# A change to a kernel

A Trainium2 kernel in raw Bass. Each change is traced through the code before it is run; then its result is given, and at the end why.

## The inputs

From the reference program:

~~~python
kernel_name = 'mk_gnn_preln_d4_gnn_r8_35d8ca'
~~~

The reference program's inputs, by name, type and shape:

~~~text
x: float32 [12500, 64]
src: int32 [212500]
dst: int32 [212500]
edge_attr_32: float32 [212500, 32]
L0_gnn_Wh: float32 [4, 64, 64]
L0_gnn_weight: float32 [256, 64]
L1_gnn_W: float32 [64, 128]
L1_gnn_b: float32 [64]
L2_gnn_W1: float32 [64, 128]
L2_gnn_as1: float32 [8, 16]
L2_gnn_ad1: float32 [8, 16]
L2_gnn_b1: float32 [128]
L2_gnn_W2: float32 [128, 128]
L2_gnn_as2: float32 [8, 16]
L2_gnn_ad2: float32 [8, 16]
L2_gnn_b2: float32 [128]
L2_gnn_W3: float32 [128, 64]
L2_gnn_as3: float32 [1, 64]
L2_gnn_ad3: float32 [1, 64]
L2_gnn_b3: float32 [64]
L2_gnn_Wp: float32 [64, 64]
L2_gnn_bp: float32 [64]
L3_gnn_u: float32 [64]
L3_gnn_W1a: float32 [96, 128]
L3_gnn_b1a: float32 [128]
L3_gnn_W1b: float32 [128, 128]
L3_gnn_b1b: float32 [128]
L3_gnn_W1c: float32 [128, 64]
L3_gnn_b1c: float32 [64]
L3_gnn_W2a: float32 [129, 128]
L3_gnn_b2a: float32 [128]
L3_gnn_W2b: float32 [128, 64]
L3_gnn_b2b: float32 [64]
~~~

## The kernel

This version passes the check below. Parts that the changes do not touch are left out, as marked.

~~~python
from contextlib import ExitStack
import numpy as np
import concourse.bass as bass
from concourse import mybir
F32 = mybir.dt.float32
BF16 = mybir.dt.bfloat16
I32 = mybir.dt.int32
ALU = mybir.AluOpType
ACT = mybir.ActivationFunctionType
AX = mybir.AxisListType
P = 128
N = 12500
# ... lines 13 to 15 left out
NT = -(-N // P)
NP = NT * P
GT = 16
GROUP = GT * P
NG = -(-E // (4 * GROUP)) * 4
IT = NG // 2
T = NG * GT
EP = T * P
TB = T // P
HEADS, CH = 8, 16
H0 = 4
BIG = 1.0e38
# ... lines 28 to 31 left out
QUADS = GT // QT
BANK = 512
CHUNK = NT // 7
CHUNKS = [slice(t, t + CHUNK) for t in range(0, NT, CHUNK)]
G4 = range(4)
B2 = range(2)
TURNS = NG // len(G4)
REAL = [min(GT, max(0, -(-E // P) - ((TURNS - 1) * len(G4) + k) * GT)) for k in G4]
assert T % P == 0 and QT * DE == P and NT % CHUNK == 0 and N < P * P
class Tally:
    def __init__(self, ph, name, per_turn=0, inc=1, ahead=0):
        self.sem, self.per_turn, self.inc, self.ahead = ph.sem(name), per_turn, inc, ahead
    def at(self, it, n):
        return it * (self.per_turn * self.inc) + (n * self.inc + self.ahead)
# ... lines 46 to 51 left out
class Phase:
# ... lines 53 to 57 left out
    def sb(self, name, shape, dt=F32):
        return self.stack.enter_context(self.nc.sbuf_tensor(f"{self.name}_{name}", shape, dt))
    def ps(self, name, shape, dt=F32):
        return self.stack.enter_context(self.nc.psum_tensor(f"{self.name}_{name}", shape, dt))
# ... lines 62 to 68 left out
    def run(self, sync=None, gpsimd=None, scalar=None, tensor=None, vector=None, keep=False, when=None):
# ... lines 70 to 88 left out
def scatter(e, table, index, rows, bound=None):
    kw = {} if bound is None else dict(bounds_check=bound, oob_is_err=False)
    return e.indirect_dma_start(table, bass.IndirectOffsetOnAxis(ap=index, axis=0), rows, None, **kw)
def over(ap, n):
    return ap.unsqueeze(len(ap.shape)).to_broadcast([*ap.shape, n])
# ... lines 94 to 106 left out
    buf, turn = k % len(G4), k // len(G4)
# ... lines 108 to 122 left out
def by_head(a, heads):
    return a.rearrange("p t (h c) -> p t h c", h=heads)
class Kernel:
    def __init__(self, nc, ins, out):
        self.nc, self.ins, self.out = nc, ins, out
        self.top = ExitStack()
    def sb(self, name, shape, dt=F32):
        return self.top.enter_context(self.nc.sbuf_tensor(name, shape, dt))
# ... lines 131 to 135 left out
        self.ident = self.sb("ident", [P, P])
# ... lines 137 to 153 left out
        ph = Phase(self.nc, "const")
        iota_i = ph.sb("iota_i", [P, P], I32)
        part_i = ph.sb("part_i", [P, 1], I32)
        filled, numbered = (ph.sem(k) for k in ("filled", "numbered"))
# ... lines 158 to 174 left out
        ph.run(gpsimd=gpsimd, vector=vector)
# ... lines 176 to 182 left out
        both = ph.ps("d_ps", [P, BANK])
        ps, off_ps = both[:, 0:P], both[:, P:P + 1]
        loaded = [Tally(ph, f"d_loaded{k}", 1, 16) for k in B2]
# ... lines 186 to 188 left out
        summed = Tally(ph, "d_summed", 2 * QUADS, ahead=2)
        set_up, opened, scanned, offsets, ve = (ph.sem(k) for k in ("d_set_up", "d_opened", "d_scanned", "d_offsets", "d_ve"))
# ... lines 191 to 240 left out
        ph = Phase(self.nc, "e0")
        U = len(G4) * QUADS
        source, out_v = by_group(self.pairs_d), by_group(out)
        ends_v = last.rearrange("a (g t) c -> g a t c", t=GT)
        rows = self.edge_rows
        key = [ph.sb(f"key{k}", [P, GT]) for k in G4]
        got = [ph.sb(f"got{k}", [P, GT, D]) for k in G4]
        equal = [ph.sb(f"equal{k}", [P, GT, P]) for k in B2]
        outs = [ph.sb(f"outs{k}", [P, GT, D]) for k in B2]
        ps_key = [ph.ps(f"ps_key{k}", [P, QT, P]) for k in B2]
        ps_sum = [ph.ps(f"ps_sum{k}", [P, QT, P]) for k in B2]
        loaded = [Tally(ph, f"loaded{k}", 1, 16) for k in G4]
        gathered = [Tally(ph, f"gathered{k}", 1, 16 * GT) for k in G4]
        stored = [Tally(ph, f"stored{k}", 2, 48, ahead=16) for k in B2]
        keyed = Tally(ph, "keyed", len(G4))
        spread = Tally(ph, "spread", U)
        equaled = Tally(ph, "equaled", U, ahead=2)
        summed = Tally(ph, "summed", U, ahead=U)
# ... lines 259 to 276 left out
        equal_b = [ph.sb(f"equal_b{k}", [P, GT, P], BF16) for k in B2]
# ... lines 278 to 301 left out
        ve, scanned, offsets, tables_made, tables_out, tables_in = (
            ph.sem(k) for k in ("ve", "scanned", "offsets", "tables_made", "tables_out", "tables_in"))
# ... lines 304 to 311 left out
        def at(q):
            return q // QUADS, slice((q % QUADS) * QT, (q % QUADS + 1) * QT)
# ... lines 314 to 521 left out
            def sums(it, q):
                k, tiles = at(q)
                e.wait_ge(gathered[k].sem, arrived(gathered, it, k))
                e.wait_ge(equaled.sem, equaled.at(it, q + 1))
                e.wait_ge(copied.sem, copied.at(it, q - 1))
                for i in range(QT):
                    t = tiles.start + i
                    last_i = e.matmul(ps_sum[q % 2][:, i, 0:D], equal[k % 2][:, t, :], got[k][:, t, :], start=True, stop=True)
                last_i.then_inc(summed.sem, 1)
# ... lines 531 to 551 left out
        ph.run(sync=sync, gpsimd=gpsimd, vector=vector, scalar=scalar, tensor=tensor)
    def sort(self):
        ph = Phase(self.nc, "sort0")
# ... lines 555 to 574 left out
        U = 2 * GT
        loaded = [Tally(ph, f"loaded{k}", 1, 48) for k in B2]
        ints = Tally(ph, "ints", 4)
        split = Tally(ph, "split", 2)
        filled = Tally(ph, "filled", 2, ahead=2)
# ... lines 580 to 731 left out
        ph.run(sync=sync, vector=vector, tensor=tensor, scalar=scalar, gpsimd=gpsimd, when=self.unsorted)
    def sort_rows(self):
        ph = Phase(self.nc, "sort1")
        n4 = len(G4)
        U = n4 * QUADS
# ... lines 737 to 742 left out
        value = [ph.sb(f"value{k}", [P, GT, 3 * D], BF16) for k in G4]
        rows = [ph.sb(f"rows{k}", [P, GT, 1 + D]) for k in G4]
# ... lines 745 to 748 left out
        before = ph.sb("before", [P, QT, P])
# ... lines 750 to 760 left out
        loaded = [Tally(ph, f"loaded{k}", 1, 16) for k in G4]
        brought = [Tally(ph, f"brought{k}", 1, 32) for k in G4]
# ... lines 763 to 781 left out
        spread = SpreadStarts(self, ph, 1, self.own_rows, self.values1, "own")
        def at(q):
            k, i = divmod(q, QUADS)
            return k, range(i * QT, (i + 1) * QT)
# ... lines 786 to 972 left out
        ph.run(sync=sync, vector=vector, tensor=tensor, scalar=scalar, gpsimd=gpsimd)
        self.own_kept.stack.close()
    def carried_pass(self, values, out, last):
        ph = Phase(self.nc, "e1")
# ... lines 977 to 980 left out
        n4 = len(G4)
        U = n4 * QUADS
        CUTS = 8
        rows_v, values_v, out_v = by_group(self.sorted_rows), by_group(values), by_group(out)
        ends_v = last.rearrange("a (g t) c -> g a t c", t=GT)
        rows = [ph.sb(f"rows{k}", [P, GT, 1 + D]) for k in G4]
        value = [ph.sb(f"value{k}", [P, GT, 3 * D], BF16) for k in G4]
        equal = [ph.sb(f"equal{k}", [P, QT, P], BF16) for k in range(U)]
        cut = [ph.sb(f"cut{k}", [P, 3, QT, D], BF16) for k in range(CUTS)]
        rest = [ph.sb(f"rest{k}", [P, QT, D]) for k in G4]
        outs = [ph.sb(f"outs{k}", [P, GT, D]) for k in G4]
# ... lines 992 to 994 left out
        loaded = [Tally(ph, f"loaded{k}", 1, 32) for k in G4]
        stored = [Tally(ph, f"stored{k}", 1, 48, ahead=48) for k in G4]
        spread = Tally(ph, "spread", U)
        equaled = Tally(ph, "equaled", U, ahead=n4)
        fills = Tally(ph, "fills", U, ahead=U)
        added = Tally(ph, "added", U, ahead=2)
# ... lines 1001 to 1006 left out
        summed = Tally(ph, "summed", U, ahead=U)
# ... lines 1008 to 1023 left out
        def sync(e):
# ... lines 1025 to 1042 left out
            with e.Fori(0, TURNS - 1) as it:
# ... lines 1044 to 1046 left out
            for k in G4:
                store(TURNS - 1, k)
            for k in G4:
                e.wait_ge(stored[k].sem, stored[k].at(0, TURNS))
        def tensor(e):
            def spread_keys(it, q):
                k, tiles, turn = place(q)
                if q % QUADS == 0:
                    e.wait_ge(loaded[k].sem, loaded[k].at(it, 1 + turn))
                e.wait_ge(equaled.sem, equaled.at(it, q + 1 - n4))
                for i in range(QT):
                    last_i = e.transpose(ps_key[q % 4][:, i, :], rows[k][:, tiles.start + i, 0:1].to_broadcast([P, P]), self.ident[:, :])
                last_i.then_inc(spread.sem, 1)
            def spread_rows(it, q):
                k, tiles, _ = place(q)
                e.wait_ge(equaled.sem, equaled.at(it, q + 1))
                e.wait_ge(added.sem, added.at(it, q - 1))
                for i in range(QT):
                    for a in range(3):
                        last_i = e.matmul(ps_fill[q % 2][:, i, 0:D], equal[q % U][:, i, :], value[k][:, tiles.start + i, a * D:(a + 1) * D],
                                          start=a == 0, stop=a == 2)
                last_i.then_inc(fills.sem, 1)
            def sums(it, q):
                e.wait_ge(cut_3.sem, cut_3.at(it, q + 1))
                e.wait_ge(copied.sem, copied.at(it, q - 1))
                for i in range(QT):
                    for a in range(3):
                        last_i = e.matmul(ps_sum[q % 2][:, i, 0:D], equal[q % U][:, i, :], cut[q % CUTS][:, a, i, :],
                                          start=a == 0, stop=a == 2)
                last_i.then_inc(summed.sem, 1)
            e.sem_inc(fills.sem, fills.ahead)
            e.sem_inc(summed.sem, summed.ahead)
            stepped(e, (8, spread_keys), (6, spread_rows), (0, sums))
        def vector(e):
            def compare(it, q):
                k, tiles, _ = place(q)
                e.wait_ge(spread.sem, spread.at(it, q + 1))
                e.wait_ge(summed.sem, summed.at(it, q + 1 - U))
                e.tensor_tensor(equal[q % U][:, :, :], ps_key[q % 4][:, :, :], over(rows[k][:, tiles, 0], P), ALU.is_equal).then_inc(equaled.sem, 1)
            def add(it, q):
                k, tiles, _ = place(q)
                e.wait_ge(fills.sem, fills.at(it, q + 1))
                e.tensor_tensor(rows[k][:, tiles, 1:], ps_fill[q % 2][:, :, 0:D], rows[k][:, tiles, 1:], ALU.add).then_inc(added.sem, 1)
            def even_rests(it, q):
                if q % 2 == 0:
# ... lines 1092 to 1094 left out
                    e.scalar_tensor_tensor(rest[q % 4][:, :, :], rows[k][:, tiles, 1:], 0.0, cut[q % CUTS][:, 0],
                                           ALU.max, ALU.subtract).then_inc(less_even.sem, 1)
# ... lines 1097 to 1099 left out
            e.sem_inc(added.sem, added.ahead)
# ... lines 1101 to 1103 left out
        def scalar(e):
            def first_part(it, q):
                k, tiles, _ = place(q)
                e.wait_ge(added.sem, added.at(it, q + 1))
                e.wait_ge(summed.sem, summed.at(it, q + 1 - CUTS))
                if q % 2:
                    e.wait_ge(cut_3.sem, cut_3.at(it, q + 1 - n4))
                    e.activation(rest[q % 4][:, :, :], rows[k][:, tiles, 1:], ACT.Relu).then_inc(relued.sem, 1)
                e.activation(cut[q % CUTS][:, 0], rows[k][:, tiles, 1:], ACT.Relu).then_inc(cut_1.sem, 1)
            def second_part(it, q):
                less = less_odd if q % 2 else less_even
                e.wait_ge(less.sem, less.at(it, q // 2 + 1))
                e.activation(cut[q % CUTS][:, 1], rest[q % 4][:, :, :], ACT.Copy).then_inc(cut_2.sem, 1)
            def copy_sums(it, q):
                k, tiles, _ = place(q)
                e.wait_ge(summed.sem, summed.at(it, q + 1))
                e.wait_ge(stored[k].sem, stored[k].at(it, 0))
                e.activation(outs[k][:, tiles, :], ps_sum[q % 2][:, :, 0:D], ACT.Copy).then_inc(copied.sem, 1)
# ... lines 1122 to 1126 left out
        def gpsimd(e):
            def odd_rests(it, q):
                if q % 2:
                    e.wait_ge(relued.sem, relued.at(it, q // 2 + 1))
                    e.wait_ge(cut_1.sem, cut_1.at(it, q + 1))
                    e.tensor_tensor(rest[q % 4][:, :, :], rest[q % 4][:, :, :], cut[q % CUTS][:, 0], ALU.subtract).then_inc(less_odd.sem, 1)
            def third_part(it, q):
                e.wait_ge(cut_2.sem, cut_2.at(it, q + 1))
                e.tensor_tensor(cut[q % CUTS][:, 2], rest[q % 4][:, :, :], cut[q % CUTS][:, 1], ALU.subtract).then_inc(cut_3.sem, 1)
            e.wait_ge(group_known, 1)
            tiles_in.gpsimd(e)
            e.sem_inc(cut_3.sem, cut_3.ahead)
            stepped(e, (3, odd_rests), (1, third_part))
        ph.run(sync=sync, tensor=tensor, vector=vector, scalar=scalar, gpsimd=gpsimd)
    def gat_pass(self, name, table, out, last, values, heads, ch):
        ph = Phase(self.nc, name)
        U = len(G4) * QUADS
        HF = heads * ch
        FG, FO = HF + heads, HF + 2 * heads
        source = by_group(self.pairs_d)
# ... lines 1147 to 1153 stand in the diff
        outs = [ph.sb(f"outs{k}", [P, GT, FO]) for k in B2]
        PW = 256 if FG > P else P
        ps_sum = [ph.ps(f"ps_sum{k}", [P, QT, PW]) for k in B2]
        loaded = [Tally(ph, f"loaded{k}", 1, 16) for k in G4]
# ... lines 1158 to 1164 stand in the diff
        turns = ph.sem("turns")
        value = [ph.sb(f"value{k}", [P, GT, HEADS]) for k in G4]
        values_v = by_group(values)
        W = GT * heads
# ... lines 1169 to 1196 stand in the diff
        def buf(k):
            return k % len(G4)
        def at(q):
            return q // QUADS, slice((q % QUADS) * QT, (q % QUADS + 1) * QT)
        def quad(k, i):
            return k * QUADS + i
        def by_tile(a):
            return a.rearrange("p (t h) -> p t h", h=heads)
        def sync(e):
            def bring_value(g, k):
                e.dma_start(value[k][:, :, :], values_v[g, :, :, :].rearrange("g p t c -> (g p) t c")).then_inc(loaded[k].sem, 16)
            def bring_equal(g, k):
                e.dma_start(equal_b[k][:, :, :], equal_v[g, :, :, :].rearrange("g p t c -> (g p) t c")).then_inc(brought[k].sem, 16)
            for k in G4:
                e.sem_inc(rows_in[k].sem, 16)
            for k in G4:
                bring_value(bass.ds(k, 1), k)
                bring_equal(bass.ds(k, 1), k)
# ... lines 1215 to 1228 stand in the diff
        def gpsimd(e):
            def group(it, k, tiles):
                e.wait_ge(rows_in[k].sem, rows_in[k].at(it, 1))
                for t in range(tiles):
                    if t % QT == 0:
                        e.wait_ge(summed.sem, summed.at(it, (k + 1) * QUADS - U + t // QT))
                        e.sem_inc(turns, 1)
                    gather(e, got[k][:, t, :], table[:, :], rows[k][:, t, 1:2]).then_inc(gathered[k].sem, 16)
            with e.Fori(0, TURNS - 1) as it:
                for k in G4:
# ... lines 1239 to 1252 stand in the diff
                t = tiles.start + i
                last_i = e.matmul(ps_sum[q % 2][:, i, 0:FG], equal[q % 4][:, i, :], got[k][:, t, :], start=True, stop=True)
            last_i.then_inc(summed.sem, 1)
        def act_copy(e, it, q):
            k, tiles = at(q)
            e.wait_ge(summed.sem, summed.at(it, q + 1))
            e.wait_ge(stored[k % 2].sem, stored[k % 2].at(it, k // 2))
            e.activation(outs[k % 2][:, tiles, 0:FG], ps_sum[q % 2][:, :, 0:FG], ACT.Copy).then_inc(copied.sem, 1)
            if q % QUADS == QUADS - 1:
                e.wait_ge(copied.sem, copied.at(it, q + 1))
                e.wait_ge(m_kept.sem, m_kept.at(it, k + 1))
                g = bass.ds(it * len(G4) + k, 1)
                e.dma_start(out_v[g, :, :, :].rearrange("g p t c -> (g p) t c"), outs[k % 2][:, :, :]).then_inc(stored[k % 2].sem, 16)
                for a in B2:
                    e.dma_start(ends_v[g, a, :, :], outs[k % 2][a * (P - 1):a * (P - 1) + 1, :, :]).then_inc(stored[k % 2].sem, 16)
        def pe_stage(e, it, new, mid, old):
# ... lines 1269 to 1348 stand in the diff
            e.wait_ge(summed.sem, summed.at(it, q - 3))
            e.activation(equal[q % 4][:, :, :], equal_b[buf(k)][:, tiles, :], ACT.Copy).then_inc(equaled.sem, 1)
        def act_stage(e, it, new, mid, old):
            def copy_and_equal(i):
                if old is not None:
# ... lines 1354 to 1373 stand in the diff
            with e.Fori(0, TURNS - 1) as it:
                for k in G4:
                    stage(e, it, k + 2, k + 1, k)
            for k in G4:
                left = [g if g < n4 else None for g in (k + 2, k + 1, k)]
                stage(e, TURNS - 1, *left)
# ... lines 1380 to 1394 stand in the diff
                e.sem_inc(stored[k].sem, stored[k].ahead)
# ... lines 1396 to 1401 stand in the diff
        ph.run(sync=sync, gpsimd=gpsimd, tensor=tensor, vector=vector, scalar=scalar)
    def attr_pass(self, name, table, out, last, weights, own_weights):
        ph = Phase(self.nc, name)
        n4, H = len(G4), 2 * D
        U = n4 * QUADS
        source, out_v, attrs_v, equal_v = (by_group(a) for a in (self.pairs_d, out, self.attr_d, self.equal_d))
        ends_v = last.rearrange("a (g t) c -> g a t c", t=GT)
        w_attr, bias_a, w_mid, b_rows, one_rows = weights
        w_own, w_right, w_left, w_c_t, w_join, bias_e = own_weights
# ... lines 1411 to 1415 left out
        rows = self.edge_rows
        got = [ph.sb(f"got{k}", [P, GT, H]) for k in G4]
        attrs = [ph.sb(f"attrs{k}", [P, GT, DE]) for k in G4]
        equal_b = [ph.sb(f"equal_b{k}", [P, GT, P], BF16) for k in G4]
        equal = [ph.sb(f"equal{k}", [P, GT, P]) for k in B2]
        outs = [ph.sb(f"outs{k}", [P, GT, H]) for k in B2]
# ... lines 1422 to 1425 left out
        loaded = [Tally(ph, f"loaded{k}", 1, 16) for k in G4]
        brought = [Tally(ph, f"brought{k}", 1, 32) for k in G4]
# ... lines 1428 to 1434 left out
        message = Tally(ph, "message", U, ahead=2)
        equaled = Tally(ph, "equaled", U, ahead=U)
        summed = Tally(ph, "summed", U, ahead=U)
        copied = Tally(ph, "copied", U, ahead=2)
        turns = ph.sem("turns")
        def at(q):
            k, i = divmod(q, QUADS)
            return k, slice(i * QT, (i + 1) * QT)
        def sync(e):
            def bring_attrs(g, k):
                e.dma_start(attrs[k][:, :, :], attrs_v[g, :, :, :].rearrange("g p t c -> (g p) t c")).then_inc(brought[k].sem, 16)
            def bring_equal(g, k):
                e.dma_start(equal_b[k][:, :, :], equal_v[g, :, :, :].rearrange("g p t c -> (g p) t c")).then_inc(brought[k].sem, 16)
            for k in G4:
                e.sem_inc(loaded[k].sem, 16)
# ... lines 1450 to 1453 left out
            with e.Fori(0, TURNS - 1) as it:
                for k in G4:
                    g = bass.ds(it * n4 + (n4 + k), 1)
                    e.wait_ge(gathered[k].sem, gathered[k].at(it, 1))
                    e.dma_start(rows[k][:, :, :], source[g, :, :, :].rearrange("g p t c -> (g p) t c")).then_inc(loaded[k].sem, 16)
# ... lines 1459 to 1462 left out
        def gpsimd(e):
            def group(it, k, tiles):
                e.wait_ge(loaded[k].sem, loaded[k].at(it, 1))
                for t in range(tiles):
                    if t % QT == 0:
                        e.wait_ge(summed.sem, summed.at(it, (k + 1) * QUADS - U + t // QT))
                        e.sem_inc(turns, 1)
                    gather(e, got[k][:, t, :], table[:, :], rows[k][:, t, 1:2]).then_inc(gathered[k].sem, 16)
            with e.Fori(0, TURNS - 1) as it:
                for k in G4:
                    group(it, k, GT)
            for k in G4:
                group(TURNS - 1, k, REAL[k])
        def pe_own_turn(e, b):
# ... lines 1477 to 1479 left out
            for t in range(ts.start, ts.stop):
                last_i = e.transpose(ps_first[b % 2][0:K2, t - ts.start, :], self.feat[:, t, 0:K2], self.ident[:, :])
            last_i.then_inc(own_up, 1)
        def pe_own(e, b):
# ... lines 1484 to 1487 left out
            for i in range(ts.stop - ts.start):
                last_i = e.matmul(ps_second[b % 2][:, i, :], h_t[b % 4][0:K2, i, :], w_own[:, :], start=True, stop=True)
            last_i.then_inc(own_made, 1)
        def act_own(e, b):
# ... lines 1492 to 1495 left out
            e.activation(h_t[b % 4][0:K2, 0:n, :], ps_first[b % 2][0:K2, 0:n, :], ACT.Copy).then_inc(own_down, 1)
# ... lines 1497 to 1500 left out
        def pe_attr(e, it, q):
            k, tiles = at(q)
            e.wait_ge(brought[k % n4].sem, brought[k % n4].at(it, 1 + k // n4))
            e.wait_ge(attr_down.sem, attr_down.at(it, q - 1))
            e.transpose(ps_at[q % 2][:, 0:P], attrs[k % n4][:, tiles, :].rearrange("p t f -> p (t f)"), self.ident[:, :]).then_inc(attr_up.sem, 1)
        def pe_first(e, it, q):
# ... lines 1507 to 1510 left out
            for i in range(QT):
                e.transpose(ps_first[q % 2][:, i, :], got[k % n4][:, tiles.start + i, :], self.ident[:, :])
                last_i = e.matmul(ps_first[q % 2][:, i, :], w_attr[:, i, :], attr_t[q % 4][:, :], start=False, stop=True,
                                  skip_group_check=True)
            last_i.then_inc(first.sem, 1)
        def pe_second(e, it, q):
# ... lines 1517 to 1519 left out
            for i in range(QT):
                last_i = e.matmul(ps_second[q % 2][:, i, :], h_t[q % 4][:, i, :], w_mid[:, :], start=False, stop=True,
                                  skip_group_check=True)
            last_i.then_inc(second.sem, 1)
        def pe_sum(e, it, q):
# ... lines 1525 to 1528 left out
            for i in range(QT):
                t = tiles.start + i
                last_i = e.matmul(ps_sum[q % 2][:, i, :], equal[k % 2][:, t, :], got[k % n4][:, t, :], start=True, stop=True)
# ... lines 1532 to 1616 left out
        ph.run(sync=sync, gpsimd=gpsimd, tensor=tensor, vector=vector, scalar=scalar)
    def finish_sums(self, name, s, out, last, FO, heads=0):
        HF = FO - 2 * heads
        ph = Phase(self.nc, name)
        rows = ph.sb("rows", [P, TB, FO])
        patch = ph.sb("patch", [P, TB, FO])
        acc_t = ph.sb("acc_t", [P, T])
        run = ph.sb("run", [P, T + 1])
        ps = [ph.ps(f"ps{k}", [P, QT, P]) for k in range(8)]
        link = self.links[:, s, :]
        loaded, patch_in, turned, kept, ve, scanned, patched, patch_out = (
            ph.sem(k) for k in ("loaded", "patch_in", "turned", "kept", "ve", "scanned", "patched", "patch_out"))
        quads = [(b0, min(QT, TB - b0)) for b0 in range(0, TB, QT)]
        NQ = len(quads)
        if heads:
            H = slice(0, heads)
            ch = HF // heads
# ... lines 1634 to 1638 left out
            picked, maxed, less, exped, summed, m_up, m_in, s_up, s_in, wide, used = (ph.sem(k) for k in (
                "picked", "maxed", "less", "exped", "summed", "m_up", "m_in", "s_up", "s_in", "wide", "used"))
            flat = [p[:, :, :].rearrange("p a b -> p (a b)") for p in ps]
            small = [flat[k][:, 0:TB * heads].rearrange("p (b h) -> p b h", h=heads) for k in (4, 5)]
# ... lines 1643 to 1646 left out
        F = HF if heads else FO
# ... lines 1648 to 1663 left out
        def tensor(e):
            e.wait_ge(loaded, 16)
            n = 0
            for to, cols, f in ins:
                for b0, m in quads:
                    if n >= NQ:
                        e.wait_ge(kept, n - NQ + 1)
                    for i in range(m):
                        last_i = e.transpose(ps[n % NQ][0:f, i, :], rows[:, b0 + i, cols], self.ident[:, :])
                    last_i.then_inc(turned, 1)
                    n += 1
            if heads:
                e.wait_ge(maxed, 1)
                for b in range(TB):
                    last_i = e.transpose(small[0][:, b, :], m_run[:, b * P:(b + 1) * P], self.ident[H, H])
# ... lines 1679 to 1682 left out
                for j, (t0, w) in enumerate(spans):
                    if j >= 2:
                        e.wait_ge(used, 2 * (j - 1))
                    for a, of in enumerate((scale, decay)):
                        last_i = e.matmul(flat[j % 2 * 2 + a][0:HF, 0:w], pick[:, :], of[:, t0:t0 + w], start=True, stop=True)
                    last_i.then_inc(wide, 1)
                e.wait_ge(summed, 1)
                for b in range(TB):
                    last_i = e.transpose(small[1][:, b, :], s_run[:, b * P:(b + 1) * P], self.ident[H, H])
# ... lines 1692 to 1764 left out
        ph.run(sync=sync, gpsimd=gpsimd if heads else None, tensor=tensor, vector=vector, scalar=scalar)
# ... lines 1766 to 1768 left out
        score = self.feat[:, :, D:D + H0]
# ... lines 1770 to 1777 left out
        ph = Phase(self.nc, "b0a")
# ... lines 1779 to 1788 left out
        wh_in, line_in, pairs_copied, ve, found, agreed, turned, kept, made, read, folded, scored = (
            ph.sem(k) for k in ("wh_in", "line_in", "pairs_copied", "ve", "found", "agreed", "turned", "kept", "made", "read",
                                "folded", "scored"))
# ... lines 1792 to 1904 left out
        ph.run(sync=sync, gpsimd=gpsimd, tensor=tensor, vector=vector, scalar=scalar)
        ph = Phase(self.nc, "b0b")
        top, top_all, total, total_all = (ph.sb(k, [P, H0]) for k in ("top", "top_all", "total", "total_all"))
# ... lines 1908 to 1913 left out
        wo_in, real, topped, top_done, less, exped, totaled, total_done, ve, weighed, made_b, read_b, halved, summed, y_out = (
            ph.sem(k) for k in ("wo_in", "real", "topped", "top_done", "less", "exped", "totaled", "total_done", "ve",
                                "weighed", "made", "read", "halved", "summed", "y_out"))
# ... lines 1917 to 1976 left out
        ph.run(sync=sync, gpsimd=gpsimd, tensor=tensor, vector=vector, scalar=scalar)
# ... lines 1978 to 1989 left out
        ph = Phase(self.nc, "b0c")
        agg, ex = ph.sb("agg", [P, NT, D]), ph.sb("ex", [P, CHUNK, D])
        w = ph.sb("w", [D, 2, D])
        bias = ph.sb("bias", [P, D])
        own = self.feat[:, :, D:2 * D]
        other = ph.sb("other", [P, NT, 3, D], BF16)
        rest, rest_own = (ph.sb(k, [P, 2, QT, D]) for k in ("rest", "rest_own"))
# ... lines 1997 to 1999 left out
        w_in, tables_out, added = ph.sem("w_in"), ph.sem("tables_out"), ph.sem("added")
# ... lines 2001 to 2072 left out
        ph.run(sync=sync, gpsimd=gpsimd, tensor=tensor, vector=vector, scalar=scalar)
# ... lines 2074 to 2081 left out
        ph = Phase(self.nc, "b1c")
        agg = self.feat[:, :, 0:D]
        own = self.feat[:, :, D:2 * D]
# ... lines 2085 to 2124 left out
        ph.run(sync=sync, gpsimd=gpsimd, tensor=tensor, vector=vector, scalar=scalar)
        self.gat_tables = opened.table, opened.own
    def gat_layer(self, n, heads, ch, table, own):
        HF = heads * ch
        FG, FO = HF + heads, HF + 2 * heads
# ... lines 2130 to 2133 left out
    def gat_next(self, n, heads, ch, tables, out, next_heads, next_ch, after=None):
        ins = self.ins
        HF = heads * ch
        FG = next_heads * next_ch + next_heads
        ph = Phase(self.nc, f"g{n}c")
# ... lines 2139 to 2178 left out
        ph.run(sync=sync, gpsimd=gpsimd, tensor=tensor, vector=vector, scalar=scalar)
        return opened.table, opened.own
    def block23(self):
        ins = self.ins
        H = 2 * D
        tables = self.gat_tables
        for n, heads, ch, after in ((1, HEADS, CH, None), (2, 1, D, ins["L2_gnn_Wp"])):
            out_g = self.gat_layer(n, HEADS, CH, *tables)
            tables = self.gat_next(n, HEADS, CH, tables, out_g, heads, ch, after)
        rows_g, own = tables
# ... lines 2189 to 2202 left out
        ph = Phase(self.nc, "g3c")
# ... lines 2204 to 2212 left out
        cut = ph.sb("cut", [3, 3, H], BF16)
# ... lines 2214 to 2321 left out
        ph.run(sync=sync, gpsimd=close.collect.gpsimd, tensor=tensor, vector=vector, scalar=scalar)
# ... lines 2323 to 2325 left out
        ph = Phase(self.nc, "b3c")
# ... lines 2327 to 2558 left out
class Merge:
# ... lines 2560 to 2565 left out
    def vector(self, e, to, acc, s, m, rows_in=None):
        heads, ch, ve, c = self.heads, self.ch, self.ve, self.c
        HF = heads * ch
# ... lines 2569 to 2595 left out
class GatClose:
    def __init__(self, kn, ph, heads, ch, table, own, out, bias_row, ring=2):
        self.kn, self.heads, self.ch, self.HF, self.table, self.own, self.ring = kn, heads, ch, heads * ch, table, own, ring
        HF, FG, FO = self.HF, self.HF + heads, self.HF + 2 * heads
# ... lines 2600 to 2711 left out
class GatOpen:
    def __init__(self, kn, ph, n, heads, ch, K, hid, ready, ring=None, after=None):
        self.ins, self.n, self.heads, self.HF, self.K, self.hid, self.ring, self.after = kn.ins, n, heads, heads * ch, K, hid, ring, after
        HF, FG = self.HF, self.HF + heads
# ... lines 2716 to 2833 left out
~~~

## The check

Each version is built for the chip and then run in the instruction-level simulator with its race detector on. The run must end, and the outputs must be finite and agree with the reference within bounds. A version can fail by a data race, a semaphore race, a deadlock, NaN or inf, wrong values, a read of memory that it has not written, or a refusal by the build. The simulator fills memory that was never written with NaN and refuses most reads of bytes that still belong to an earlier tile. The race detector takes semaphore waits and drains, with what follows from them, as order. Queue order serves between TensorE's matmuls and transposes, except in the row-tile case below; on another engine it does not order a compute instruction's write after an earlier compute instruction's read, whatever the distance. It also counts as data races, when nothing orders them, two engines on one PSUM bank and 32-partition quadrant, reads included; two matmuls from different row tiles of one tiling mode into one bank and quadrant; and two Pool instructions in which different Q7 cores both read or both write the same 16 partitions, the cores being counted from each operand's start partition. A wait on an engine's compute instruction covers its earlier compute instructions. Most reads of SBUF or PSUM bytes last written under another tensor's name are refused, padding included.

## Change 1, to the kernel above

~~~diff
--- before.py
+++ after.py
@@ -1147,7 +1147,6 @@
         out_v = by_group(out)
         ends_v = last.rearrange("a (g t) c -> g a t c", t=GT)
         rows = self.edge_rows
-        key = [ph.sb(f"key{k}", [P, GT]) for k in G4]
         got = [ph.sb(f"got{k}", [P, GT, FG]) for k in G4]
         equal = [ph.sb(f"equal{k}", [P, QT, P]) for k in G4]
         equal_b = [ph.sb(f"equal_b{k}", [P, GT, P], BF16) for k in G4]
@@ -1158,7 +1157,6 @@
         rows_in = [Tally(ph, f"rows_in{k}", 1, 16) for k in G4]
         gathered = [Tally(ph, f"gathered{k}", 1, 16 * GT) for k in G4]
         stored = [Tally(ph, f"stored{k}", 2, 48, ahead=16) for k in B2]
-        keyed = Tally(ph, "keyed", len(G4))
         equaled = Tally(ph, "equaled", U, ahead=U)
         summed = Tally(ph, "summed", U, ahead=U)
         copied = Tally(ph, "copied", U, ahead=2)
@@ -1169,28 +1167,38 @@
         n4 = len(G4)
         key_rep = [ph.sb(f"key_rep{k}", [P, GT, heads]) for k in B2]
         key_t = [ph.sb(f"key_t{k}", [P, P]) for k in B2]
+        link = [ph.sb(f"link{k}", [P, P]) for k in B2]
         mask = [ph.sb(f"mask{k}", [P, P + 1]) for k in B2]
-        score = ph.sb("score", [P, GT, heads])
+        ends_score = [ph.sb(f"ends_score{k}", [P, P]) for k in B2]
+        own = ph.sb("own", [P, GT, heads])
+        total = ph.sb("total", [P, P])
+        score = ph.sb("score", [P, P])
         run = ph.sb("run", [P, P])
         top = ph.sb("top", [P, P])
-        diff = ph.sb("diff", [P, GT, heads])
-        small = [ph.ps(f"small{k}", [P, 4, P]) for k in B2]
+        less = ph.sb("less", [P, P])
+        ex = ph.sb("ex", [P, P])
+        up = [ph.ps(f"up{k}", [P, 3, P]) for k in B2]
+        down = [ph.ps(f"down{k}", [P, 2, P]) for k in B2]
         equal_v = by_group(self.equal_d)
         brought = [Tally(ph, f"brought{k}", 1, 16) for k in G4]
-        cut = [ph.sb(f"cut{k}", [P, 3, GT, heads], BF16) for k in B2]
-        rest = [ph.sb(f"rest{k}", [P, 2, GT, heads]) for k in B2]
-        cuts = Tally(ph, "cuts", 5 * n4, ahead=5 * n4)
         repeated = Tally(ph, "repeated", n4)
         key_up = Tally(ph, "key_up", n4, ahead=2)
-        key_down = Tally(ph, "key_down", n4)
-        filled = Tally(ph, "filled", n4, ahead=2)
-        masked = Tally(ph, "masked", 2 * n4)
-        scores = Tally(ph, "scores", 4 * n4)
-        score_up = Tally(ph, "score_up", n4)
+        value_up = Tally(ph, "value_up", n4)
+        key_down = Tally(ph, "key_down", n4, ahead=2)
+        linked = Tally(ph, "linked", n4)
+        masked = Tally(ph, "masked", n4, ahead=2)
+        spread = Tally(ph, "spread", n4, ahead=2)
+        picked = Tally(ph, "picked", n4)
+        score_up = Tally(ph, "score_up", n4, ahead=1)
+        added = Tally(ph, "added", n4, ahead=2)
+        leaked = Tally(ph, "leaked", n4)
+        scanned = Tally(ph, "scanned", n4)
         topped = Tally(ph, "topped", n4)
-        top_up = Tally(ph, "top_up", n4)
-        less = Tally(ph, "less", n4)
+        lessened = Tally(ph, "lessened", n4)
         exped = Tally(ph, "exped", n4)
+        top_down = Tally(ph, "top_down", n4)
+        ex_down = Tally(ph, "ex_down", n4, ahead=1)
+        weighed = Tally(ph, "weighed", n4, ahead=2)
         m_kept = Tally(ph, "m_kept", n4, ahead=2)
         message = Tally(ph, "message", n4, ahead=2)
         edges, again = ph.sem("edges"), ph.sem("again")
@@ -1215,14 +1223,15 @@
             with e.Fori(0, TURNS - 1) as it:
                 for k in G4:
                     g = bass.ds(it * len(G4) + (len(G4) + k), 1)
-                    e.wait_ge(cuts.sem, cuts.at(it, 5 * (k + 1)))
+                    e.wait_ge(value_up.sem, value_up.at(it, k + 1))
                     bring_value(g, k)
+                    e.wait_ge(repeated.sem, repeated.at(it, k + 1))
                     e.wait_ge(gathered[k].sem, gathered[k].at(it, 1))
                     e.dma_start(rows[k][:, :, :], source[g, :, :, :].rearrange("g p t c -> (g p) t c")).then_inc(rows_in[k].sem, 16)
                     e.wait_ge(equaled.sem, equaled.at(it, (k + 1) * QUADS))
                     bring_equal(g, k)
             for k in G4:
-                e.wait_ge(keyed.sem, keyed.at(TURNS - 1, k + 1))
+                e.wait_ge(repeated.sem, repeated.at(TURNS - 1, k + 1))
                 e.wait_ge(gathered[k].sem, arrived(gathered, TURNS - 1, k))
                 e.dma_start(rows[k][:, :, :], source[k, :, :, :]).then_inc(again, 16)
             e.wait_ge(again, 4 * 16)
@@ -1239,14 +1248,10 @@
                     group(it, k, GT)
             for k in G4:
                 group(TURNS - 1, k, REAL[k])
-        def dve_key(e, it, k):
-            e.wait_ge(rows_in[buf(k)].sem, rows_in[buf(k)].at(it, 1 + k // len(G4)))
-            e.wait_ge(loaded[buf(k)].sem, loaded[buf(k)].at(it, 1 + k // len(G4)))
-            e.wait_ge(summed.sem, summed.at(it, (k + 1) * QUADS - U))
-            e.tensor_copy(key[buf(k)][:, :], rows[buf(k)][:, :, 0]).then_inc(keyed.sem, 1)
         def pe_sum(e, it, q):
             k, tiles = at(q)
             e.wait_ge(message.sem, message.at(it, k + 1))
+            e.wait_ge(weighed.sem, weighed.at(it, k + 1))
             e.wait_ge(equaled.sem, equaled.at(it, q + 1))
             e.wait_ge(copied.sem, copied.at(it, q - 1))
             for i in range(QT):
@@ -1269,80 +1274,65 @@
             def sums(i):
                 if old is not None:
                     pe_sum(e, it, quad(old, i))
+            if new is not None:
+                u = up[new % 2]
+                e.wait_ge(repeated.sem, repeated.at(it, new + 1))
+                e.wait_ge(key_down.sem, key_down.at(it, new - 1))
+                e.transpose(u[0:W, 0, :], key_rep[new % 2][:, :, :].rearrange("p t h -> p (t h)"), self.ident[:, :]).then_inc(key_up.sem, 1)
+                e.wait_ge(loaded[buf(new)].sem, loaded[buf(new)].at(it, 1 + new // n4))
+                e.wait_ge(spread.sem, spread.at(it, new - 1))
+                e.transpose(u[0:W, 1, :], value[buf(new)][:, :, 0:heads], self.ident[:, :]).then_inc(value_up.sem, 1)
             sums(0)
             if mid is not None:
-                sm = small[mid % 2]
-                e.wait_ge(cuts.sem, cuts.at(it, 5 * mid + 5))
-                e.wait_ge(brought[buf(mid)].sem, brought[buf(mid)].at(it, 1 + mid // n4))
-                e.wait_ge(key_down.sem, key_down.at(it, mid + 1))
-                for t in range(GT):
-                    for a in range(3):
-                        last_i = e.matmul(sm[:, 1, t * heads:(t + 1) * heads], equal_b[buf(mid)][:, t, :],
-                                          cut[mid % 2][:, a, t, :], start=a == 0, stop=a == 2)
-                last_i.then_inc(filled.sem, 1)
-                e.wait_ge(scores.sem, scores.at(it, 4 * mid + 2))
-                e.transpose(sm[0:W, 2, :], score[:, :, :].rearrange("p t h -> p (t h)"), self.ident[:, :]).then_inc(score_up.sem, 1)
+                e.wait_ge(picked.sem, picked.at(it, mid + 1))
+                e.wait_ge(added.sem, added.at(it, mid - 1))
+                e.transpose(up[mid % 2][0:W, 2, :], own[:, :, :].rearrange("p t h -> p (t h)"), self.ident[:, :]).then_inc(score_up.sem, 1)
             sums(1)
+            sums(2)
             if mid is not None:
                 e.wait_ge(topped.sem, topped.at(it, mid + 1))
-                e.transpose(sm[:, 3, :], top[:, :], self.ident[:, :]).then_inc(top_up.sem, 1)
-            sums(2)
+                e.wait_ge(m_kept.sem, m_kept.at(it, mid - 1))
+                e.transpose(down[mid % 2][:, 1, :], top[:, :], self.ident[:, :]).then_inc(top_down.sem, 1)
+                e.wait_ge(exped.sem, exped.at(it, mid + 1))
+                e.wait_ge(message.sem, message.at(it, mid - 1))
+                e.wait_ge(weighed.sem, weighed.at(it, mid - 1))
+                e.transpose(down[mid % 2][:, 0, :], ex[:, :], self.ident[:, :]).then_inc(ex_down.sem, 1)
             sums(3)
+        def dve_stage(e, it, new, mid, old):
             if new is not None:
-                sm = small[new % 2]
-                e.wait_ge(repeated.sem, repeated.at(it, new + 1))
-                e.wait_ge(message.sem, message.at(it, new - 1))
-                e.wait_ge(m_kept.sem, m_kept.at(it, new - 1))
-                e.transpose(sm[0:W, 0, :], key_rep[new % 2][:, :, :].rearrange("p t h -> p (t h)"), self.ident[:, :]).then_inc(key_up.sem, 1)
-        def dve_stage(e, it, new, mid, old):
+                e.wait_ge(rows_in[buf(new)].sem, rows_in[buf(new)].at(it, 1 + new // n4))
+                e.wait_ge(key_up.sem, key_up.at(it, new - 1))
+                e.tensor_copy(key_rep[new % 2][:, :, :], over(rows[buf(new)][:, :, 0], heads)).then_inc(repeated.sem, 1)
             if mid is not None:
-                sm, m, rows_mid = small[mid % 2], mask[mid % 2], got[buf(mid)]
-            if new is not None:
-                dve_key(e, it, new)
-                e.wait_ge(keyed.sem, keyed.at(it, new + 1))
-                e.wait_ge(key_up.sem, key_up.at(it, new - 1))
-                e.tensor_copy(key_rep[new % 2][:, :, :], over(key[buf(new)][:, :], heads)).then_inc(repeated.sem, 1)
-                e.wait_ge(filled.sem, filled.at(it, new - 1))
-                v, c3, r = value[buf(new)][:, :, 0:heads], cut[new % 2], rest[new % 2]
-                e.tensor_copy(c3[:, 0], v).then_inc(cuts.sem, 1)
-                e.wait_ge(cuts.sem, cuts.at(it, 5 * new + 1))
-                e.tensor_tensor(r[:, 0], v, c3[:, 0], ALU.subtract).then_inc(cuts.sem, 1)
-                e.wait_ge(cuts.sem, cuts.at(it, 5 * new + 2))
-                e.tensor_copy(c3[:, 1], r[:, 0]).then_inc(cuts.sem, 1)
-                e.wait_ge(cuts.sem, cuts.at(it, 5 * new + 3))
-                e.tensor_tensor(r[:, 1], r[:, 0], c3[:, 1], ALU.subtract).then_inc(cuts.sem, 1)
-                e.wait_ge(cuts.sem, cuts.at(it, 5 * new + 4))
-                e.tensor_copy(c3[:, 2], r[:, 1]).then_inc(cuts.sem, 1)
-            if mid is not None:
-                e.wait_ge(filled.sem, filled.at(it, mid + 1))
+                u, m, rows_mid = up[mid % 2], mask[mid % 2], got[buf(mid)]
                 e.wait_ge(gathered[buf(mid)].sem, arrived(gathered, it, mid))
-                e.wait_ge(message.sem, message.at(it, mid))
-                e.tensor_tensor(diff[:, :, :], by_tile(sm[:, 1, 0:W]), rows_mid[:, :, HF:FG], ALU.add).then_inc(scores.sem, 1)
-                e.wait_ge(scores.sem, scores.at(it, 4 * mid + 1))
-                e.scalar_tensor_tensor(score[:, :, :], diff[:, :, :], 0.2, diff[:, :, :], ALU.mult, ALU.max).then_inc(scores.sem, 1)
-            if mid is not None:
+                e.wait_ge(score_up.sem, score_up.at(it, mid))
+                e.tensor_copy(own[:, :, :], rows_mid[:, :, HF:FG]).then_inc(picked.sem, 1)
                 e.wait_ge(score_up.sem, score_up.at(it, mid + 1))
-                e.wait_ge(masked.sem, masked.at(it, 2 * mid + 2))
-                e.tensor_tensor_scan(run[0:W, :], m[0:W, 0:P], sm[0:W, 2, :], 0.0, ALU.add, ALU.max).then_inc(scores.sem, 1)
-                e.wait_ge(scores.sem, scores.at(it, 4 * mid + 3))
+                e.wait_ge(spread.sem, spread.at(it, mid + 1))
+                e.tensor_tensor(total[0:W, :], u[0:W, 2, :], ends_score[mid % 2][0:W, :], ALU.add).then_inc(added.sem, 1)
+                e.wait_ge(added.sem, added.at(it, mid + 1))
+                e.scalar_tensor_tensor(score[0:W, :], total[0:W, :], 0.2, total[0:W, :], ALU.mult, ALU.max).then_inc(leaked.sem, 1)
+                e.wait_ge(leaked.sem, leaked.at(it, mid + 1))
+                e.wait_ge(masked.sem, masked.at(it, mid + 1))
+                e.tensor_tensor_scan(run[0:W, :], m[0:W, 0:P], score[0:W, :], 0.0, ALU.add, ALU.max).then_inc(scanned.sem, 1)
+                e.wait_ge(scanned.sem, scanned.at(it, mid + 1))
+                e.wait_ge(ex_down.sem, ex_down.at(it, mid))
                 e.tensor_tensor_scan(top[0:W, ::-1], m[0:W, P:0:-1], run[0:W, ::-1], 0.0, ALU.add, ALU.max).then_inc(topped.sem, 1)
-            if mid is not None:
-                e.wait_ge(top_up.sem, top_up.at(it, mid + 1))
-                e.tensor_tensor(diff[:, :, :], score[:, :, :], by_tile(sm[:, 3, 0:W]), ALU.subtract).then_inc(less.sem, 1)
-            if mid is not None:
-                e.wait_ge(exped.sem, exped.at(it, mid + 1))
-                e.wait_ge(m_kept.sem, m_kept.at(it, mid + 1))
-                weight = by_tile(sm[:, 1, 0:W])
-                e.tensor_copy(weight, rows_mid[:, :, HF:FG]).then_inc(scores.sem, 1)
-                e.wait_ge(scores.sem, scores.at(it, 4 * mid + 4))
-                hs = by_head(rows_mid[:, :, 0:HF], heads)
-                e.tensor_tensor(hs, hs, over(weight, ch), ALU.mult).then_inc(message.sem, 1)
+                e.wait_ge(topped.sem, topped.at(it, mid + 1))
+                e.tensor_tensor(less[0:W, :], score[0:W, :], top[0:W, :], ALU.subtract).then_inc(lessened.sem, 1)
             if new is not None:
                 e.wait_ge(key_down.sem, key_down.at(it, new + 1))
-                m, k_t = mask[new % 2], key_t[new % 2]
-                e.tensor_tensor(m[0:W, 1:P], k_t[0:W, 1:P], k_t[0:W, 0:P - 1], ALU.is_equal).then_inc(masked.sem, 1)
-                e.wait_ge(masked.sem, masked.at(it, 2 * new + 1))
-                e.tensor_scalar(m[0:W, 1:P], m[0:W, 1:P], -1.0, BIG, ALU.add, ALU.mult).then_inc(masked.sem, 1)
+                m, k_t, ln = mask[new % 2], key_t[new % 2], link[new % 2]
+                e.tensor_tensor(ln[0:W, 1:P], k_t[0:W, 1:P], k_t[0:W, 0:P - 1], ALU.is_equal).then_inc(linked.sem, 1)
+                e.wait_ge(linked.sem, linked.at(it, new + 1))
+                e.tensor_scalar(m[0:W, 1:P], ln[0:W, 1:P], -1.0, BIG, ALU.add, ALU.mult).then_inc(masked.sem, 1)
+                e.wait_ge(value_up.sem, value_up.at(it, new + 1))
+                e.tensor_tensor_scan(ends_score[new % 2][0:W, :], ln[0:W, :], up[new % 2][0:W, 1, :], 0.0, ALU.mult, ALU.add).then_inc(spread.sem, 1)
+            if mid is not None:
+                e.wait_ge(ex_down.sem, ex_down.at(it, mid + 1))
+                hs = by_head(rows_mid[:, :, 0:HF], heads)
+                e.tensor_tensor(hs, hs, over(by_tile(down[mid % 2][:, 0, 0:W]), ch), ALU.mult).then_inc(message.sem, 1)
         def act_equal(e, it, q):
             k, tiles = at(q)
             e.wait_ge(brought[buf(k)].sem, brought[buf(k)].at(it, 1 + k // n4))
@@ -1354,20 +1344,24 @@
                     act_copy(e, it, quad(old, i))
                 if (old if i < 2 else mid) is not None:
                     act_equal(e, it, quad(mid - 1 if old is None else old, i + 2))
+            if new is not None:
+                e.wait_ge(key_up.sem, key_up.at(it, new + 1))
+                e.wait_ge(masked.sem, masked.at(it, new - 1))
+                e.activation(key_t[new % 2][0:W, :], up[new % 2][0:W, 0, :], ACT.Copy).then_inc(key_down.sem, 1)
             copy_and_equal(0)
             copy_and_equal(1)
             if mid is not None:
-                sm = small[mid % 2]
-                e.wait_ge(less.sem, less.at(it, mid + 1))
-                e.activation(got[buf(mid)][:, :, HF:FG], diff[:, :, :], ACT.Exp).then_inc(exped.sem, 1)
+                d = down[mid % 2]
+                e.wait_ge(lessened.sem, lessened.at(it, mid + 1))
+                e.wait_ge(ex_down.sem, ex_down.at(it, mid))
+                e.activation(ex[0:W, :], less[0:W, :], ACT.Exp).then_inc(exped.sem, 1)
+                e.wait_ge(top_down.sem, top_down.at(it, mid + 1))
                 e.wait_ge(stored[mid % 2].sem, stored[mid % 2].at(it, mid // 2))
-                e.activation(outs[mid % 2][:, :, FG:FO], by_tile(sm[:, 3, 0:W]), ACT.Copy).then_inc(m_kept.sem, 1)
+                e.activation(outs[mid % 2][:, :, FG:FO], by_tile(d[:, 1, 0:W]), ACT.Copy).then_inc(m_kept.sem, 1)
+                e.wait_ge(ex_down.sem, ex_down.at(it, mid + 1))
+                e.activation(got[buf(mid)][:, :, HF:FG], by_tile(d[:, 0, 0:W]), ACT.Copy).then_inc(weighed.sem, 1)
             copy_and_equal(2)
             copy_and_equal(3)
-            if new is not None:
-                e.wait_ge(key_up.sem, key_up.at(it, new + 1))
-                e.wait_ge(message.sem, message.at(it, new - 1))
-                e.activation(key_t[new % 2][0:W, :], small[new % 2][0:W, 0, :], ACT.Copy).then_inc(key_down.sem, 1)
         def staged(e, stage):
             stage(e, 0, 0, None, None)
             stage(e, 0, 1, 0, None)
@@ -1380,15 +1374,18 @@
         def tensor(e):
             e.sem_inc(summed.sem, summed.ahead)
             e.sem_inc(key_up.sem, key_up.ahead)
-            e.sem_inc(filled.sem, filled.ahead)
+            e.sem_inc(ex_down.sem, ex_down.ahead)
+            e.sem_inc(score_up.sem, score_up.ahead)
             staged(e, pe_stage)
         def vector(e):
-            e.sem_inc(message.sem, message.ahead)
-            e.sem_inc(cuts.sem, cuts.ahead)
-            e.memset(mask[0][:, :], -BIG).then_inc(edges, 1)
-            e.memset(mask[1][:, :], -BIG).then_inc(edges, 1)
+            for made in (message, masked, spread, added):
+                e.sem_inc(made.sem, made.ahead)
+            for k in B2:
+                e.memset(mask[k][:, :], -BIG).then_inc(edges, 1)
+                e.memset(link[k][:, 0:1], 0.0).then_inc(edges, 1)
             e.memset(top[:, :], 0.0).then_inc(edges, 1)
-            e.wait_ge(edges, 3)
+            e.memset(ex[:, :], 0.0).then_inc(edges, 1)
+            e.wait_ge(edges, 6)
             staged(e, dve_stage)
         def scalar(e):
             for k in B2:
@@ -1396,6 +1393,9 @@
             e.sem_inc(copied.sem, copied.ahead)
             e.sem_inc(equaled.sem, equaled.ahead)
             e.sem_inc(m_kept.sem, m_kept.ahead)
+            e.sem_inc(key_down.sem, key_down.ahead)
+            e.sem_inc(weighed.sem, weighed.ahead)
+            e.wait_ge(edges, 6)
             staged(e, act_stage)
             for k in B2:
                 e.wait_ge(stored[k].sem, stored[k].at(0, NG // 2))
~~~

### Trace

1. The diff, hunk by hunk, all in `gat_pass`.
- Hunks 1 and 2: SBUF `key` and tally `keyed` are removed.
- Hunk 3: new SBUF `link`, `ends_score`, `own`, `total`, `less`, `ex`; `score` becomes [P, P]. PSUM `small` [P,4,P] is replaced by `up` [P,3,P] and `down` [P,2,P], two each. `cut`, `rest` and `cuts` go. New tallies arrive; `key_down` gains ahead=2.
- Hunk 4: sync waits on `value_up` and `repeated` before reloading `value` and `rows`.
- Hunk 5: `dve_key` goes; `pe_sum` also waits on `weighed`.
- Hunk 6: TensorE transposes into `up` slots 0, 1, 2 and `down` slots 1, 0. VectorE works in transposed layout, and a `link` scan replaces the `equal_b` matmuls.
- Hunk 7: ScalarE copies `key_t` first, then runs Exp into `ex`, then makes two reads of `down`.
- Hunks 8 and 9: ahead increments, memsets, `edges` counts to 6.

2. PSUM space. A partition holds 8 banks of 2048 bytes. `QT * DE == P` is asserted, but QT's value is in lines left out. `sums(0..3)` per group means QUADS = 4, so QT = GT/4 = 4.
- `ps_sum` with PW=256 takes 4×256×4 = 4096 bytes each, 8192 for two.
- `up` takes 3×128×4 = 1536 bytes each and `down` 1024 each, 5120 together.
- The total is 13312 bytes packed, or exactly 8 banks if each tensor is rounded to a bank, so both fit.
- How the builder aligns PSUM tensors is not printed. Either way `down[0]` is 1024 contiguous bytes after 8192+3072 = 11264, or bank-aligned. The span 11264..12288 lies inside bank 5, so both of its slots share one bank under either layout.

3. Stage order. `staged` opens with (new=0), then (new=1, mid=0). The loop then runs (k+2, k+1, k). Tallies with per_turn 4 give at(it,n) = 4·it + n + ahead.

4. Is the opening live? Stage (0,–,–):
- VectorE waits `key_up.at(0,-1)` = 1, and ahead 2 meets it. It copies `key_rep` and `repeated` becomes 1.
- TensorE waits `repeated` ≥ 1 and `key_down.at(0,-1)` = 1, which ScalarE's ahead meets. It transposes and `key_up` becomes 3.
- ScalarE waits `key_up.at(0,1)` = 3, copies, and `key_down` becomes 3, matching VectorE's `key_down.at(0,1)` = 3.
The counts agree and the stage advances.

5. Is `up[0]` used by two engines at once in this same stage? TensorE writes `u[0:W, 0, :]`, then `u[0:W, 1, :]`. Between the two writes it waits only for these:
- `loaded[buf(new)]`, which is a DMA;
- `spread.at(it, new - 1)` = 0−1+2 = 1, met by VectorE's opening `sem_inc`.

ScalarE reads `up[new % 2][0:W, 0, :]` after `key_up.at(it, new + 1)`, which the first transpose raises. That wait orders the read after slot 0 is written and says nothing about the second transpose. TensorE's `key_down.at(it, new - 1)` wait names the copy of group new−2, not this one. ScalarE never waits on `value_up`.

6. Do slots 0 and 1 of `up[0]` share a bank? Slot 0 is bytes 0..512 of the tensor and slot 1 is bytes 512..1024. `up[0]` follows `ps_sum`, whose size is 8192 bytes (4096 with PW=128), both whole banks. So both slots lie in one bank, on partitions 0..W−1.

W = 16×8 = 128 in the first layers, which covers all four quadrants. The Trainium skill, "PSUM — Partial Sum Buffer", states that two different engines on one bank and quadrant collide even at disjoint columns. It advises guarding by bank, not by address. The TensorE write of slot 1 and the ScalarE read of slot 0 are therefore unordered on one bank and quadrant, from group 0 onward.

7. The removed waits confirm what changed. In the passing version `small` had each access chained: the fill matmuls waited `key_down.at(it, mid + 1)` before writing slot 1, which put ScalarE's slot-0 read first. That wait left with the block, and the slot-1 transpose has no counterpart.

8. Slot 2 of `up[mid%2]`. TensorE waits `picked.at(it, mid+1)`. On VectorE, the `picked` copy of group mid is issued after the previous stage's `spread` scan, which read slot 1. A wait on an engine's compute instruction covers its earlier compute instructions, so that read is ordered. The scan followed `key_down.at(new+1)`, so ScalarE's read is ordered as well. That access is closed.

9. The next slot-0 write to the same tensor, for group new. VectorE read slot 2 of group new−2 in the previous stage (`added`). TensorE waits `repeated.at(it, new+1)`, raised by a later VectorE instruction, which covers that read.

10. `down[mid%2]`, at stage (1,0,–).
- TensorE writes slot 1 (`top_down`), waits `exped.at(0,1)`, then writes slot 0.
- ScalarE runs Exp, raises `exped`, waits `top_down`, then reads `d[:, 1, 0:W]`.
- TensorE's slot-0 write waits `message` and `weighed` at mid−1, which are the aheads here, and it does not wait on `m_kept` for this group.
So the `exped` increment releases TensorE's write, and nothing orders that write against ScalarE's read, on the bank of step 2. This is a second conflict.

11. After `ex_down.at(it, mid+1)`, ScalarE reads `d[:, 0, 0:W]` for `weighed`, and VectorE reads `down[mid % 2][:, 0, 0:W]` for `message`. Both wait on the same count and neither waits on the other. The check counts read against read by two engines on one bank and quadrant, which makes a third conflict.

12. Unwritten memory.
- `ln[0:W, :]` has column 0 from the memset and columns 1..127 from `is_equal`.
- `top` and `ex` are fully memset before their full transposes. ScalarE waits `edges` ≥ 6, which is 2+2+1+1 increments.
- `ends_score`, `own`, `total`, `score` and `less` are each written under their own name before the first read.
None is read early.

13. Operand legality. Each VectorE instruction takes at most one PSUM input, and all start at partition 0. `value[...][:, :, 0:heads]` is a three-dimensional transpose input with 16×heads columns. Whether the builder accepts it unflattened is not shown by any printed line, and it remains a possible refusal.

14. Values. The scan with ALU.mult and ALU.add carries a running sum along equal keys. It equals the old `equal_b` matmul only if `values` is nonzero at segment starts alone, and the lines that fill it are left out. This would matter only after the races.

15. Sync at the last trip: `repeated.at(TURNS-1, k+1)` reaches at most 4·TURNS, one increment per group, so that wait is met.

16. Weighing. The bank conflict of steps 5 and 6 is unordered on every schedule and occurs in the first group of the first `gat_pass`. Steps 10 and 11 add two more, one stage later. A refusal of the three-dimensional transpose operand would come earlier, but it is only possible. The forecast is a data race, the PSUM bank conflict on `up[0]` between TensorE's slot-1 transpose and ScalarE's `key_t` copy.

Verdict before the run: it fails with a data race (chance of passing: 4 in 100).

### Result

The version failed with a data race.

~~~text
PsumBankConflict: PSUM bank conflict (core 0): PE WRITE(eg1_up0) and the earlier Activation READ(eg1_up0) both use PSUM bank 4, partitions 0-31, and nothing orders them: the earlier instruction is Activation instruction #8486 and engine PE is only synchronized with Activation instructions through #8485.
Prior Instruction I-16911 : ACT Activation wait:S[eg1_masked]>=1 out=[dt.float32@eg1_key_t0_set:[[128, 128], [1, 128]]] in=[dt.float32@eg1_up0_set:[[384, 128], [1, 128]], 0, 1, 0] func=ActivationFunctionType.Copy  update:S[eg1_key_down]++1
Current Instruction I-17367 :  PE Matmult wait:S[eg1_spread]>=1 out=[dt.float32@eg1_up0_set+128:[[384, 128], [1, 128]]] in=[dt.float32@ident_set:[[128, 128], [1, 128]], dt.float32@eg1_value0_set:[[128, 128], [1, 128]]] start_tensor_calc=True stop_tensor_calc=True is_transpose=True tile_size=(128, 128) tile_position=(0, 0)  update:S[eg1_value_up]++1
~~~

## Trying a fix

Steps 5 and 6 found this. `eg1_up0` at `+128` is TensorE's slot-1 write, Activation #8486 is the unordered `key_t` read, and bank 4 is shared. Steps 10 and 11 name the same slip in `down`. Whole-bank tensors remove the packing doubt of step 2.

~~~diff
--- before.py
+++ after.py
@@ -1178,6 +1178,6 @@
         less = ph.sb("less", [P, P])
         ex = ph.sb("ex", [P, P])
-        up = [ph.ps(f"up{k}", [P, 3, P]) for k in B2]
-        down = [ph.ps(f"down{k}", [P, 2, P]) for k in B2]
+        up = [ph.ps(f"up{k}", [P, 4, P]) for k in B2]
+        down = [ph.ps(f"down{k}", [P, 4, P]) for k in B2]
         equal_v = by_group(self.equal_d)
         brought = [Tally(ph, f"brought{k}", 1, 16) for k in G4]
@@ -1282,4 +1282,5 @@
                 e.wait_ge(loaded[buf(new)].sem, loaded[buf(new)].at(it, 1 + new // n4))
                 e.wait_ge(spread.sem, spread.at(it, new - 1))
+                e.wait_ge(key_down.sem, key_down.at(it, new + 1))
                 e.transpose(u[0:W, 1, :], value[buf(new)][:, :, 0:heads], self.ident[:, :]).then_inc(value_up.sem, 1)
             sums(0)
@@ -1297,4 +1298,5 @@
                 e.wait_ge(message.sem, message.at(it, mid - 1))
                 e.wait_ge(weighed.sem, weighed.at(it, mid - 1))
+                e.wait_ge(m_kept.sem, m_kept.at(it, mid + 1))
                 e.transpose(down[mid % 2][:, 0, :], ex[:, :], self.ident[:, :]).then_inc(ex_down.sem, 1)
             sums(3)
@@ -1333,4 +1335,5 @@
                 e.wait_ge(ex_down.sem, ex_down.at(it, mid + 1))
                 hs = by_head(rows_mid[:, :, 0:HF], heads)
+                e.wait_ge(weighed.sem, weighed.at(it, mid + 1))
                 e.tensor_tensor(hs, hs, over(by_tile(down[mid % 2][:, 0, 0:W]), ch), ALU.mult).then_inc(message.sem, 1)
         def act_equal(e, it, q):
~~~

The three waits put `key_t`'s copy before slot 1, `m_kept` before the `ex` transpose, and `weighed` before `message`. None waits on a later result of its own chain, so no deadlock is expected. The four small PSUM tensors take four banks beside the four of `ps_sum`, exactly the eight available. The remaining risk is the value scan, which rests on left-out contents of `values`; passing is likely. Chance of passing: 84 in 100.

The patched version passed the check.

The pass confirms that the three waits leave no reported race, deadlock or wrong value; the patched version was not run on a chip. They cure the fault in `up` and the `down` conflicts of steps 10 and 11. Given up are overlaps between engines and the smaller sizes declared for `up` and `down`. Widening `up` and `down` to four slots guards against a packing that is not printed; no run tested it alone, so its need is unproven.

## Why change 1 failed

The rule comes from the Trainium skill, "PSUM — Partial Sum Buffer": two engines on one bank and quadrant collide even at disjoint columns. Before the change, `key_down.at(it, mid + 1)` held the slot-1 matmuls behind the copy.

A chip is harmed too whenever the accesses overlap: that page reports status 1004 and mostly wrong reads. The failing version was not run on a chip either.

The trace in hindsight. Steps 5 and 6 decided it. Steps 2 and 6 rested on QT and on PSUM placement, both unprinted; bank 4 agrees with them, after 8192 bytes of `ps_sum`.

The doubt of step 13 is settled, since the three-dimensional `value` operand was built. Step 14 rested on left-out lines; the patched version keeps the `link` scan, so its values meet the check. The conflicts of steps 10 and 11 were not reached in the failing run, and the patched version orders both.

To carry over. When a change packs several slots of one PSUM tensor into a bank, list every access to that bank in stage order. Check that each write another engine makes to the bank and quadrant either comes before what the reader waits on or itself waits on that read; a wait on the write of the reader's own slot is not enough. Two readers on different engines need an order as well.
